# A change to a kernel

A Trainium2 kernel in raw Bass. Each change is traced through the code before it is run; then its result is given, and at the end why.

## The inputs

The reference program's inputs, by name, type and shape:

~~~text
x: float32 [3125, 128]
src: int32 [103125]
dst: int32 [103125]
edge_attr_32: float32 [103125, 32]
L0_gnn_Wq: float32 [256, 128]
L0_gnn_bq: float32 [256]
L0_gnn_Wk: float32 [256, 128]
L0_gnn_bk: float32 [256]
L0_gnn_Wv: float32 [256, 128]
L0_gnn_bv: float32 [256]
L0_gnn_We: float32 [256, 32]
L0_gnn_Wskip: float32 [128, 128]
L0_gnn_bskip: float32 [128]
L0_gnn_ln1_g: float32 [128]
L0_gnn_ln1_b: float32 [128]
L0_gnn_W1: float32 [256, 128]
L0_gnn_b1: float32 [256]
L0_gnn_W2: float32 [128, 256]
L0_gnn_b2: float32 [128]
L0_gnn_ln2_g: float32 [128]
L0_gnn_ln2_b: float32 [128]
L1_gnn_W0: float32 [128, 256]
L1_gnn_as0: float32 [4, 64]
L1_gnn_ad0: float32 [4, 64]
L1_gnn_b0: float32 [256]
L1_gnn_W1: float32 [256, 256]
L1_gnn_as1: float32 [4, 64]
L1_gnn_ad1: float32 [4, 64]
L1_gnn_b1: float32 [256]
L1_gnn_W2: float32 [256, 128]
L1_gnn_as2: float32 [4, 32]
L1_gnn_ad2: float32 [4, 32]
L1_gnn_b2: float32 [128]
L2_gnn_base_w_src: float32 [128, 128]
L2_gnn_spline_w_src: float32 [128, 128, 11]
L2_gnn_base_w_dst: float32 [128, 128]
L2_gnn_spline_w_dst: float32 [128, 128, 11]
L2_gnn_double_attn: float32 [1, 4, 32]
L2_gnn_bias: float32 [128]
L2_gnn_prelu_a: float32 []
L3_gnn_Wq: float32 [4, 128, 32]
L3_gnn_Wk: float32 [4, 128, 32]
L3_gnn_Wv: float32 [4, 128, 32]
~~~

## The kernel

This version passes the check below. Parts that the changes do not touch are left out, as marked.

~~~python
from contextlib import ExitStack
import numpy as np
import concourse.bass as bass
from concourse import mybir
F32 = mybir.dt.float32
I32 = mybir.dt.int32
BF16 = mybir.dt.bfloat16
ALU = mybir.AluOpType
ACT = mybir.ActivationFunctionType
X = mybir.AxisListType.X
P = 128
N = 3125
# ... lines 13 to 26 left out
SIZES = [GC] * 34 + [7, 6, 6]
# ... lines 28 to 33 left out
QK = 4
QN = QK * P
RING = 3
OWN_AT = NCH % RING * CT
SLOTS = RING * GC
HALO = GE + 2
EPAIRS = E + 1 + GE + 2
ROW = CT + 2
assert BASE[NCH] == NGR and QN >= -(-NGR // RG) * RG and SHORT == list(range(FULL, NCH)) and SIZES == sorted(SIZES)[::-1]
assert NB % G == 0
class Ctx:
# ... lines 45 to 49 left out
    def sb(self, name, shape, dt=F32, stack=None):
        return (stack or self.keep).enter_context(self.nc.sbuf_tensor(name, shape, dt))
    def dram(self, name, shape, dt=F32):
        return self.nc.dram_tensor(name, shape, dt, kind="Internal").ap()
# ... lines 54 to 64 left out
    def sb(self, name, shape, dt=F32):
        return self.stack.enter_context(self.nc.sbuf_tensor(f"{self.name}_{name}", shape, dt))
# ... lines 67 to 103 left out
def behind(eng, sem, value):
    if not (isinstance(value, int) and value <= 0):
        eng.wait_ge(sem, value)
def bcast(ap, shape, axis):
    return ap.unsqueeze(axis).to_broadcast(shape)
def prepare(c, T, x_in, heads_in, dst_rows, pairs, W, table):
    nc = c.nc
    ph = Phase(c, "prep")
# ... lines 112 to 121 left out
    before = ph.sb("before", [NB, 1])
# ... lines 123 to 129 left out
    S = ph.sb("S", [P, NB + 1])
# ... lines 131 to 162 left out
    with nc.Block() as block:
        @block.gpsimd
        def _(g):
            g.iota(i_col[:], [[P, 1]], base=0, channel_multiplier=1).then_inc(s("iotas"), 1)
            g.iota(i_blk[:], [[P, 1]], base=0, channel_multiplier=P).then_inc(s("iotas"), 1)
            g.iota(i_row[:], [[1, P]], base=0, channel_multiplier=0).then_inc(s("iotas"), 1)
            g.iota(i_grp[:], [[P, QK]], base=0, channel_multiplier=1).then_inc(s("iotas"), 1)
# ... lines 170 to 175 left out
            g.indirect_dma_start(out=row_i[:], out_offset=None, in_=dst_rows[:, :],
                                 in_offset=bass.IndirectOffsetOnAxis(ap=tile_i[:], axis=0)
                                 ).then_inc(s("row_in"), 16)
            g.wait_ge(s("e0i"), 1)
            for k in range(QK):
                g.indirect_dma_start(out=gp[:, k, :, :].rearrange("p e o -> p (e o)"), out_offset=None, in_=pairs[:, :],
                                     in_offset=bass.IndirectOffsetOnAxis(ap=e0i[:, k:k + 1], axis=0)
                                     ).then_inc(s("edges_in"), 16)
        @block.sync
        def _(sp):
# ... lines 186 to 194 left out
            rows = d_pen.rearrange("(k q u) e -> u q k e", k=QK, u=2)
            for u in range(2):
                sp.dma_start(rows[u], penf[:, :, u * P:u * P + P + 1]).then_inc(s("pen_out"), 16)
# ... lines 198 to 238 left out
        def _(v):
# ... lines 240 to 243 left out
            v.memset(T.one[:], 1.0)
# ... lines 245 to 248 left out
            v.tensor_copy(T.iota[:], i_row[:])
# ... lines 250 to 282 left out
            ch.link(v.scalar_tensor_tensor(e0[:], qid[:], float(GE), e0r[:], ALU.mult, ALU.add))
            ch.link(v.tensor_scalar(e0[:], e0[:], float(E), None, ALU.min))
            v.tensor_copy(e0i[:], e0[:]).then_inc(s("e0i"), 1)
            v.tensor_scalar(blk128[:], blk1[:], -1.0, float(P), ALU.add, ALU.mult)
            v.tensor_scalar(meta[:, :, 0], blk1[:], -1.0, None, ALU.add).then_inc(s("meta"), 1)
            ch.link(v.tensor_copy(meta[:, :, 1], e0[:]))
            v.nop(nofuse=True).then_inc(s("meta"), 1)
            in_ch = Chain(v, s("dve_in"))
            v.wait_ge(s("x_in"), 32)
            v.wait_ge(s("weights_in"), 48)
            node_in.vector(v, in_ch, 0)
            v.wait_ge(s("edges_in"), QK * 16)
            ch.link(v.tensor_copy(dstf[:], gp[:, :, :, 1]))
            v.tensor_tensor(relf[:], dstf[:, :, 1:GE + 1], bcast(blk128[:], [P, QK, GE], 2), ALU.subtract
                            ).then_inc(s("relf"), 1)
            v.wait_ge(s("relf"), 1)
            v.tensor_scalar(rel_b[:], relf[:], 255.0, None, ALU.min).then_inc(s("rel_b"), 1)
            v.tensor_copy(srcf[:], gp[:, :, 1:GE + 1, 0]).then_inc(s("srcf"), 1)
            ch.link(v.tensor_tensor(newf[:], dstf[:, :, 1:GE + 2], dstf[:, :, 0:GE + 1], ALU.not_equal))
            v.tensor_scalar(penf[:], newf[:], LOW, None, ALU.mult).then_inc(s("penf"), 1)
            v.tensor_scalar(later, newf[:, :, 0:GE], 0.0, NEG, ALU.is_equal, ALU.mult).then_inc(s("later"), 1)
            v.wait_ge(s("penf"), 1)
            for u in range(2):
                v.tensor_reduce(meta[:, :, 2 + u], penf[:, :, u * P:u * P + P], X, ALU.min).then_inc(s("meta"), 1)
                v.tensor_reduce(meta[:, :, 4 + u], penf[:, :, u * P + 1:u * P + P + 1], X, ALU.min
                                ).then_inc(s("meta"), 1)
            for n, tab in enumerate((T.rel, T.src, T.flag)):
                for u in range(2):
                    v.wait_ge(s("cols_ps"), 2 * n + u + 1)
                    v.tensor_copy(cols(tab[:], u), pt[:, 5 + (2 * n + u) % 3, :]).then_inc(s("cols"), 1)
            node_in.vector(v, in_ch, 1)
            v.wait_ge(s("cols"), 6)
            for k in SHORT:
                v.tensor_copy(firsts[:, 0, k:k + 1], T.rel[0:1, 2 * BASE[k]:2 * BASE[k] + 1])
            v.tensor_copy(firsts[:, 0, 0:FULL], T.rel[0:1, 0:FULL * CT].rearrange("p (c t) -> p c t", t=CT)[:, :, 0]
                          ).then_inc(s("firsts"), 1)
            v.wait_ge(s("meta_in"), 16)
            v.tensor_copy(T.blk[:], meta_row[:, :, 0])
            v.tensor_copy(T.e0[:], meta_row[:, :, 1])
            for k in SHORT:
                v.tensor_copy(firsts[:, 1, k:k + 1], meta_row[:, BASE[k]:BASE[k] + 1, 0])
            v.tensor_copy(firsts[:, 1, 0:FULL], meta_row[:, 0:BASE[FULL], 0].rearrange("p (c g) -> p c g", g=GC)[:, :, 0]
                          ).then_inc(s("firsts"), 1)
            for d in range(2):
                at = 1 - d
                whole = meta_row[:, 0:BASE[FULL], 2 + 2 * d:4 + 2 * d].rearrange("p (c g) o -> p c g o", g=GC)
                v.tensor_copy(T.pent[:, 0:FULL, d, at:CT + at].rearrange("p c (g u) -> p c g u", u=2), whole)
                for k in SHORT:
                    n = 2 * SIZES[k]
                    v.tensor_copy(T.pent[:, k, d, at:n + at].rearrange("p (g u) -> p g u", u=2),
                                  meta_row[:, BASE[k]:BASE[k + 1], 2 + 2 * d:4 + 2 * d])
                    v.memset(T.pent[:, k, d, n + at:CT + at], 0.0)
            v.wait_ge(s("firsts_ps"), 2)
            v.tensor_copy(T.first[:], pt[:, 6, 0:NCH])
            v.tensor_scalar(T.chosen[:], pt[:, 5, 0:NCH], T.pid[:], None, ALU.is_equal).then_inc(s("chosen"), 1)
            for i in range(2, NG):
                node_in.vector(v, in_ch, i)
        @block.scalar
        def _(a):
            for i in range(NG):
                node_in.scalar(a, i)
            a.wait_ge(s("h_out"), 16 * NG)
    ph.close()
def message_pass(c, T, name, kind, H, C, W, F, table, nd, acc, attr=None, att=None, ring=None, own_to=None):
    nc = c.nc
    ph = Phase(c, name)
    s = ph.sem
    gat, conv, dot, gatv2 = [kind == k for k in ("gat", "conv", "dot", "gatv2")]
    HT = H * ROW
# ... lines 352 to 360 stand in the diff
    lg = ph.sb("lg", [P, RING if conv else 1, HT])
    shrink = ph.sb("shrink", [P, H])
    ex_ps = ph.ps("ex_ps", [P, 4 if conv else EXB, 512])
    sc_ps = ph.ps("sc_ps", [P, SCB, 512])
    mx_ps = ph.ps("mx_ps", [P, 512])
    if not conv:
        off = ph.sb("off", [P, 2, 2, P], BF16)
    if gatv2:
        z = ph.sb("z", [P, 2, 2, F])
        raw = ph.sb("raw", [P, H * CT])
        inval = ph.sb("inval", [P, CT])
        top1 = ph.sb("top1", [P, 1])
        most = ph.sb("most", [1, 4])
        delta = ph.sb("delta", [1, 2])
    else:
        low = ph.sb("low", [P, HT])
        shrink_log = ph.sb("shrink_log", [P, H])
        fwd, bwd, whole = [ph.sb(n, [HT, P]) for n in ("fwd", "bwd", "whole")]
        runs = ph.sb("runs", [1, 2, HT + 1])
        into = ph.sb("into", [HT, 2])
        delta = ph.sb("delta", [1, H])
        passes = ph.sb("passes", [1, 2, HT])
        pen = ph.sb("pen", [HT, P + 1])
        V_T, ROWS, INTO, WHOLE, DELTA = 0, P, 352, 360, 480
        row_of = lambda d: mx_ps[0:1, ROWS + d * HT:ROWS + (d + 1) * HT]
    by_head = lambda ap: ap.rearrange("p (h t) -> p h t", h=H)
    tiles_of = lambda ap: by_head(ap)[:, :, 0:CT]
    if gat:
        ex_sum = ph.sb("ex_sum", [P, CT, 8])
        sums = ph.sb("sums", [P, HT])
        leaky = ph.sb("leaky", [P, HT])
        own = ph.sb("own", [P, HT])
        low_own = ph.sb("low_own", [P, HT])
    if not gatv2:
        p_sb = ph.sb("p_sb", [P, RING, HT])
    if dot:
        spare = T.flag[:]
        prod = spare[:, 0:4 * P].rearrange("p (b u f) -> p b u f", b=2, u=2)
        raw = spare[:, 4 * P:4 * P + HT]
    if conv:
        junk = ph.sb("junk", [P, 2, H, W])
        msgs = ph.sb("msgs", [P, 2, 2, F])
    tiles_in = lambda ap, ct: by_head(ap)[:, :, 0:ct]
    def steps(eng, step):
        for i in range(NCH + 2):
            step(i, i % RING, i // RING, i < NCH, 0 < i <= NCH, i > 1, i > 2)
    with nc.Block() as block:
        @block.gpsimd
        def _(gp):
            for ch in range(NCH):
                r = ch % RING
                gp.wait_ge(s("ix"), ch + 1)
                for g in range(SIZES[ch]):
                    if ch >= RING:
                        gp.wait_ge(s("scat"), BASE[ch - RING] + g + 1)
                    gp.nop(nofuse=True)
                    for u in range(2):
                        t = 2 * g + u
                        width = P if conv else W
                        gp.indirect_dma_start(out=ring[:, r, t, 0:width], out_offset=None, in_=table[:, :],
                                              in_offset=bass.IndirectOffsetOnAxis(ap=ixb[:, r, t:t + 1], axis=0)
                                              ).then_inc(s(f"got{r * GC + g}"), 16)
        @block.sync
        def _(sp):
            def landed(ch):
                for g in range(SIZES[ch]):
                    sp.wait_ge(s(f"got{ch % RING * GC + g}"), 32 * (ch // RING) + 32)
                sp.nop(nofuse=True).then_inc(s("chunk_in"), 1)
            def numbers(k):
                behind(sp, s("ohT"), RG * (k - RB + 1))
                sp.dma_start(rel_row[:, k % RB].rearrange("p g e -> p (g e)"),
                             T.d_rel[RG * k:RG * (k + 1), :].rearrange("g e -> (g e)").partition_broadcast(P)
                             ).then_inc(s(f"rel_in{k % RB}"), 16)
            def attributes(ch, r, g):
                n = BASE[ch] + g
                first = sp.value_load(T.e0[0:1, bass.ds(n, 1)], min_val=0, max_val=E)
                if ch >= RING:
                    sp.wait_ge(s("scat"), BASE[ch - RING] + g + 1)
                sp.dma_start(ring[:, r, 2 * g:2 * g + 2, P:P + 32],
                             attr[bass.ds(first, GE), :].rearrange("(u p) f -> p u f", p=P)
                             ).then_inc(s(f"attr_in{r * GC + g}"), 16)
            def own_rows(i, to):
                sp.dma_start(to[:, i * G:(i + 1) * G, :], rows_of(table, i)).then_inc(s("own_in"), 16)
            for ch in range(NCH):
                for g in range(SIZES[ch]):
                    if (BASE[ch] + g) % RG == 0:
                        numbers((BASE[ch] + g) // RG)
                    if conv:
                        attributes(ch, ch % RING, g)
                if gat and ch:
                    landed(ch - 1)
                if ch == RING and own_to is not None:
                    for i in range(NG):
                        own_rows(i, own_to)
            if gat:
                landed(NCH - 1)
            if kept is not None:
                for i in range(NG):
                    sp.wait_ge(s("scat"), BASE[NCH - RING + ((i + 1) * G - 1) // CT + 1])
                    own_rows(i, kept[:, OWN_AT:])
            if gat:
                sp.wait_ge(s("own_in"), 16 * NG)
            for b in range(RB):
                sp.wait_ge(s(f"rel_in{b}"), 16 * len(range(b, -(-NGR // RG), RB)))
            if conv:
                for b in range(SLOTS):
                    uses = [ch for ch in range(b // GC, NCH, RING) if SIZES[ch] > b % GC]
                    sp.wait_ge(s(f"attr_in{b}"), 16 * len(uses))
        @block.vector
        def _(v):
            mc = Chain(v, s("dve_max"), {"gat": 5, "dot": 2, "conv": 2, "gatv2": 6}[kind])
# ... lines 472 to 478 stand in the diff
                n = BASE[i] + g
                if conv and at == 0:
                    v.wait_ge(s(f"got{r * GC + g}"), 32 * use + 32)
                    v.wait_ge(s(f"attr_in{r * GC + g}"), 16 * use + 16)
                    behind(v, s("logits"), 2 * n)
                    for u in range(2):
                        t = 2 * g + u
                        v.wait_ge(s("ex"), 2 * n + u + 1)
                        for h in range(H):
                            last = v.scalar_tensor_tensor(junk[:, u, h, :], ring[:, r, t, :], 1.0,
                                                          ex_ps[:, 2 * (n % 2) + u, h * W:(h + 1) * W], ALU.mult, ALU.mult,
                                                          accum_out=lg[:, r, h * ROW + t:h * ROW + t + 1])
                        last.then_inc(s("logits"), 1)
                if dot:
                    val = prod[:, n % 2]
                    if at == 0:
                        v.wait_ge(s(f"got{r * GC + g}"), 32 * use + 32)
                        v.wait_ge(s("ex"), n + 1)
                        behind(v, s("logits"), n - 1)
                        v.nop(nofuse=True)
                        v.tensor_tensor(val, ring[:, r, 2 * g:2 * g + 2, 0:P],
                                        ex_ps[:, n % EXB, 0:2 * P].rearrange("p (u f) -> p u f", u=2), ALU.mult
                                        ).then_inc(s("prod"), 1)
                    if at == 1:
                        if g == 0:
                            behind(v, s("by_v"), i)
                        v.wait_ge(s("prod"), n + 1)
                        v.tensor_reduce(tiles_of(raw).rearrange("p h t -> p t h")[:, 2 * g:2 * g + 2, :],
                                        val.rearrange("p u (h c) -> p u h c", h=H), X, ALU.add).then_inc(s("logits"), 1)
                if gatv2:
                    val = z[:, n % 2].rearrange("p u (h c) -> p u h c", h=H)
                    if at == 0:
                        v.wait_ge(s(f"got{r * GC + g}"), 32 * use + 32)
                        v.wait_ge(s("ex"), n + 1)
                        behind(v, s("logits"), n - 1)
                        v.nop(nofuse=True)
                        v.tensor_tensor(z[:, n % 2], ring[:, r, 2 * g:2 * g + 2, :],
                                        ex_ps[:, n % EXB, 0:2 * F].rearrange("p (u f) -> p u f", u=2), ALU.add
                                        ).then_inc(s("z"), 1)
                    if at == 1:
                        v.wait_ge(s("z"), n + 1)
                        v.scalar_tensor_tensor(val[:, :, :, 0:C], val[:, :, :, 0:C], 0.0,
                                               bcast(att[:].rearrange("p (h c) -> p h c", h=H), [P, 2, H, C], 1),
                                               ALU.max, ALU.mult).then_inc(s("bent"), 1)
                    if at == 2:
                        if g == 0:
                            behind(v, s("by_v"), i)
                        v.wait_ge(s("bent"), n + 1)
                        v.tensor_reduce(raw[:, 2 * g * H:(2 * g + 2) * H].rearrange("p (u h) -> p u h", u=2), val, X, ALU.add
                                        ).then_inc(s("logits"), 1)
            def messages(i, r, g):
                if conv:
                    return
                if g == 0:
                    v.wait_ge(s("p"), (2 if gat else 1) * (i + 1))
                rows = ring[:, r, 2 * g:2 * g + 2, :]
                if gatv2:
                    rows = rows.rearrange("p u (h c) -> p u h c", h=H)
                    val = rows[:, :, :, 0:C]
                    v.tensor_tensor(val, val, rows[:, :, :, C:].to_broadcast([P, 2, H, C]), ALU.mult
                                    ).then_inc(s("msg"), 1)
                    return
                val = rows[:, :, W - F:].rearrange("p u (h c) -> p u h c", h=H)[:, :, :, 0:C + 1]
                w = tiles_of(p_sb[:, r, :]).rearrange("p h t -> p t h")[:, 2 * g:2 * g + 2, :]
                v.tensor_tensor(val, val, bcast(w, [P, 2, H, C + 1], 3), ALU.mult).then_inc(s("msg"), 1)
            def add(i, g):
                m = BASE[i] + g
                block_of = v.value_load(T.blk[0:1, bass.ds(m, 1)], min_val=0, max_val=NB - 1)
                v.wait_ge(s("scat"), m + 1)
                v.nop(nofuse=True)
                v.wait_ge(s("added"), m + SCB)
                here = acc[:, bass.ds(block_of, 1), :].rearrange("p o f -> p (o f)")
                v.tensor_tensor(here, here, sc_ps[:, m % SCB, 0:F], ALU.add).then_inc(s("added"), 1)
            def shrink_sums(ch):
                v.wait_ge(s("shrink"), ch + 1)
                block_of = v.value_load(T.blk[0:1, bass.ds(BASE[ch], 1)], min_val=0, max_val=NB - 1)
                v.nop(nofuse=True)
                v.wait_ge(s("added"), BASE[ch] + SCB)
                if gatv2:
                    here = acc[:, bass.ds(block_of, 1), :].rearrange("p o f -> p (o f)")
                    v.tensor_scalar(here, here, shrink[:, 0:1], None, ALU.mult).then_inc(s("shrunk"), 1)
                else:
                    here = acc[:, bass.ds(block_of, 1), :].rearrange("p o (h c) -> p (o h) c", h=H)
                    v.tensor_tensor(here, here, bcast(shrink[:], [P, H, F // H], 2), ALU.mult).then_inc(s("shrunk"), 1)
                v.wait_ge(s("shrunk"), ch + 1)
            def node_maxima(ch, r, at):
                base = leaky[:] if gat else lg[:, r if conv else 0, :]
                v_T = mx_ps[0:HT, V_T:V_T + P]
                ct = 2 * SIZES[ch]
                if at == -1:
                    mc.begin(ch)
                    if ct < CT:
                        for of in [leaky[:], own[:]] if gat else []:
                            v.memset(by_head(of)[:, :, ct:CT], LOW)
                        v.memset(by_head(lg[:, r if conv else 0, :])[:, :, ct:CT], LOW).then_inc(s("short"), 1)
                        v.wait_ge(s("short"), ch - FULL + 1)
                    if gat:
# ... lines 576 to 589 left out
                        mc.link(v.tensor_tensor(tiles_in(own[:], ct), of[:, 1],
                                                bcast(T.flag[:, bass.ds(2 * BASE[ch], ct)], [P, H, ct], 1), ALU.add))
# ... lines 592 to 620 left out
                if at == 7:
# ... lines 622 to 624 left out
                    if gat:
# ... lines 626 to 629 left out
                if at == 9:
                    v.wait_ge(s("delta_all"), ch + 1)
                    v.nop(nofuse=True)
                    coming = lg[0:1, (r + 1) % RING if conv else 0, :]
                    v.tensor_copy(by_head(coming)[:, :, CT + 1], by_head(runs[:, 0, 0:HT])[:, :, CT])
                    v.tensor_scalar(shrink_log[:], mx_ps[:, DELTA:DELTA + H], 0.0, T.chosen[:, bass.ds(ch, 1)],
                                    ALU.min, ALU.mult).then_inc(s("shrink_log"), 1)
            def all_maximum(ch, at):
                if at == -1:
                    mc.begin(ch)
                    ct = 2 * SIZES[ch]
                    mc.link(v.tensor_scalar(inval[:, 0:ct], T.rel[:, bass.ds(2 * BASE[ch], ct)], P - 0.5, NEG,
                                            ALU.is_gt, ALU.mult))
                    v.wait_ge(s("logits"), BASE[ch + 1])
                    behind(v, s("p"), ch)
# ... lines 645 to 660 left out
            def step(i, r, use, reads, maxima, sums_, before):
                part = lambda at: all_maximum(i - 1, at) if gatv2 else node_maxima(i - 1, (r - 1) % RING, at)
                read = SIZES[i] if reads else 0
                summed = SIZES[i - 2] if sums_ else 0
                if conv and sums_:
# ... lines 666 to 668 left out
                for g in range(GC):
                    if conv and g + 1 < summed:
                        one_hot(i - 2, g + 1)
                    if g < read:
                        logits(i, r, g, use, 0)
                    if g < summed:
                        messages(i - 2, (r + 1) % RING, g)
                    if g < read:
                        logits(i, r, g, use, 1)
                    if g < 2 and before:
                        add(i - 3, SIZES[i - 3] - 2 + g)
                    if 2 <= g < summed:
                        add(i - 2, g - 2)
                    if g < read:
                        logits(i, r, g, use, 2)
                    if maxima:
                        part(g)
                    if g == 1 and sums_:
                        shrink_sums(i - 2)
            if gat:
                v.memset(leaky[:], LOW)
                v.memset(own[:], LOW)
            if not gatv2:
                v.memset(lg[:], LOW)
            v.memset(acc, 0.0).then_inc(s("added"), SCB)
            if conv:
                v.memset(ring[:, :, :, W - 1:W], 1.0)
            if gatv2:
                v.memset(most[:], LOW).then_inc(s("blank"), 1)
            else:
                v.memset(runs[:], LOW).then_inc(s("blank"), 1)
            v.wait_ge(s("blank"), 1)
            steps(v, step)
            add(NCH - 1, SIZES[NCH - 1] - 2)
            add(NCH - 1, SIZES[NCH - 1] - 1)
            v.wait_ge(s("added"), NGR + SCB)
        @block.tensor
        def _(pe):
            def expand(i, r, g, use):
                n = BASE[i] + g
                block_of = pe.value_load(T.blk[0:1, bass.ds(n, 1)], min_val=0, max_val=NB - 1)
                mine = nd[:, bass.ds(block_of, 1), :].rearrange("p o w -> p (o w)")
                pe.wait_ge(s("ohT"), n + 1)
                pe.nop(nofuse=True)
                if gat:
                    for u in range(2):
                        t = 2 * g + u
                        at = t % 12 * 24
                        last = pe.matmul(ex_ps[:, t // 12, at:at + 24], ohT[:, n % OHB, u, :], mine, start=True, stop=True)
                    last.then_inc(s("ex"), 1)
                if dot or gatv2:
                    behind(pe, s("prod" if dot else "z"), n - EXB + 1)
                    pe.nop(nofuse=True)
                    width = P if dot else F
                    for u in range(2):
                        last = pe.matmul(ex_ps[:, n % EXB, u * width:(u + 1) * width], ohT[:, n % OHB, u, :],
                                         mine[:, 0:width], start=True, stop=True)
                    last.then_inc(s("ex"), 1)
                if conv:
                    for u in range(2):
                        behind(pe, s("logits"), 2 * n - 3 + u)
                        pe.nop(nofuse=True)
                        pe.matmul(ex_ps[:, 2 * (n % 2) + u, 0:F], ohT[:, n % OHB, u, :], mine, start=True, stop=True
                                  ).then_inc(s("ex"), 1)
            def scatter(i, r, g):
                m = BASE[i] + g
                pe.wait_ge(s("oh"), m + 1)
                pe.wait_ge(s("msg"), m + 1)
                pe.wait_ge(s("added"), m + 1)
# ... lines 738 to 744 stand in the diff
                    if conv:
                        pe.wait_ge(s("logits"), 2 * BASE[ch + 1])
                        if ch >= FULL:
                            pe.wait_ge(s("short"), ch - FULL + 1)
                    else:
                        pe.wait_ge(s("by_v"), ch + 1)
                    behind(pe, s("shrink_log"), ch)
                    pe.nop(nofuse=True)
                    pe.transpose(mx_ps[0:HT, V_T:V_T + P], lg[:, r if conv else 0, :], T.ident[:]).then_inc(s("v_T"), 1)
                if at == 2:
                    pe.wait_ge(s("ends"), 2 * ch + 2)
                    pe.nop(nofuse=True)
                    pe.transpose(row_of(0), fwd[:, P - 1:P], T.turn[0:HT, 0:HT])
                    pe.transpose(row_of(1), bwd[:, 0:1], T.ident[0:HT, 0:HT]).then_inc(s("rows_T"), 1)
                if at == 4:
                    pe.wait_ge(s("runs"), 2 * ch + 2)
                    pe.nop(nofuse=True)
                    pe.transpose(mx_ps[0:HT, INTO:INTO + 1], runs[:, 0, 0:HT], T.ident[0:1, 0:1])
                    pe.transpose(mx_ps[0:HT, INTO + 1:INTO + 2], runs[:, 1, 1:HT + 1], T.ident[0:1, 0:1]
                                 ).then_inc(s("into_T"), 1)
                if at == 6:
                    pe.wait_ge(s("whole"), ch + 1)
                    pe.nop(nofuse=True)
                    pe.transpose(mx_ps[:, WHOLE:WHOLE + HT], whole[:], T.ident[0:HT, 0:HT]).then_inc(s("whole_T"), 1)
                if at == 8:
                    pe.wait_ge(s("delta"), ch + 1)
                    pe.nop(nofuse=True)
                    pe.matmul(mx_ps[:, DELTA:DELTA + H], T.ones[:], delta[:], start=True, stop=True
                              ).then_inc(s("delta_all"), 1)
            def all_maximum(ch, at):
                if at == 0:
                    pe.wait_ge(s("by_v"), ch + 1)
                    pe.nop(nofuse=True)
                    pe.transpose(mx_ps[0:1, 0:P], top1[:], T.ident[:]).then_inc(s("v_T"), 1)
                if at == 2:
                    pe.wait_ge(s("delta"), ch + 1)
                    pe.nop(nofuse=True)
                    pe.matmul(mx_ps[:, P:P + 2], T.ones[:], delta[:], start=True, stop=True).then_inc(s("delta_all"), 1)
            def step(i, r, use, reads, maxima, sums_, before):
                read = SIZES[i] if reads else 0
                summed = SIZES[i - 2] if sums_ else 0
# ... lines 786 to 802 stand in the diff
            def turned_one_hot(i, g):
                n = BASE[i] + g
                if n % RG == 0:
                    a.wait_ge(s(f"rel_in{n // RG % RB}"), 16 * (n // RG // RB) + 16)
                a.nop(nofuse=True)
                a.activation(offT[:, n % 2, :], rel_row[:, n // RG % RB, n % RG, :], ACT.Abs, bias=T.pid[:],
                             scale=-1.0).then_inc(s("offT"), 1)
            def one_hot(m):
                for u in range(2):
                    last = a.activation(off[:, m % 2, u, :], T.iota[:], ACT.Abs, bias=T.rel[:, bass.ds(m * 2 + u, 1)],
                                        scale=-1.0)
                last.then_inc(s("off"), 1)
            def one_hots(i, g, reads, sums_):
                n, m = BASE[i] + g if reads else None, BASE[i - 2] + g if sums_ else None
                if reads:
                    turned_one_hot(i, g)
                if sums_ and not conv:
                    one_hot(m)
                if reads:
                    a.wait_ge(s("offT"), n + 1)
                    behind(a, s("ex"), (2 if conv else 1) * (n - OHB + 1))
                    a.nop(nofuse=True)
                    a.activation(ohT[:, n % OHB].rearrange("p u e -> p (u e)"), offT[:, n % 2, :], ACT.Relu, bias=T.one[:],
# ... lines 826 to 834 stand in the diff
                    a.wait_ge(s("p"), i + 1)
                behind(a, s("scat"), m - 1)
                a.nop(nofuse=True)
                for u in range(2):
                    t = 2 * g + u
                    for h in range(H):
                        last = a.activation(msgs[:, m % 2, u, h * W:(h + 1) * W], ring[:, r, t, :], ACT.Copy,
                                            scale=p_sb[:, r, h * ROW + t:h * ROW + t + 1])
                last.then_inc(s("msg"), 1)
            def indices(ch, r):
                a.copy(ixb[:, r, 0:2 * SIZES[ch]], T.src[:, bass.ds(2 * BASE[ch], 2 * SIZES[ch])]).then_inc(s("ix"), 1)
            def tile_passes(ch):
                a.copy(pen[:], T.pen[0:HT, bass.ds(ch, 1), :].rearrange("p o e -> p (o e)")).then_inc(s("passes"), 1)
                a.copy(passes[:].rearrange("p d (h t) -> p d h t", h=H),
                       T.pent[:, bass.ds(ch, 1), :, :].rearrange("p o d t -> p (o d) t").unsqueeze(2)
                       .to_broadcast([1, 2, H, ROW])).then_inc(s("passes"), 1)
            def weights(ch, r):
                ct = 2 * SIZES[ch]
                if gat:
                    a.wait_ge(s("low"), 2 * ch + 1)
                    a.nop(nofuse=True)
                    q_at = ring[:, r, 0:ct, :].rearrange("p t (h c) -> p h t c", h=H)[:, :, :, C + 1]
                    a.activation(q_at, tiles_in(low_own[:], ct), ACT.Exp).then_inc(s("p"), 1)
                    a.wait_ge(s("low"), 2 * ch + 2)
                else:
                    a.wait_ge(s("low"), ch + 1)
                a.nop(nofuse=True)
                if gatv2:
                    a.activation(ring[:, r, 0:ct, :].rearrange("p t (h c) -> p t h c", h=H)[:, :, :, C],
                                 lg[:, 0, 0:H * ct].rearrange("p (t h) -> p t h", h=H), ACT.Exp,
                                 bias=T.level[:, ch, 0:1]).then_inc(s("p"), 1)
                    a.activation(shrink[:, 0:1], T.level[:, ch, 1:2], ACT.Exp).then_inc(s("shrink"), 1)
                else:
                    a.activation(p_sb[:, r, :], low[:], ACT.Exp).then_inc(s("p"), 1)
                if ch + RING < NCH:
                    indices(ch + RING, r)
                if not gatv2:
                    tile_passes(ch + 1)
            def shrinks(ch):
                a.wait_ge(s("shrink_log"), ch + 1)
                a.nop(nofuse=True)
                a.activation(shrink[:], shrink_log[:], ACT.Exp).then_inc(s("shrink"), 1)
            def step(i, r, use, reads, maxima, sums_, before):
                read = SIZES[i] if reads else 0
                summed = SIZES[i - 2] if sums_ else 0
                for g in range(GC):
                    one_hots(i, g, g < read, g < summed)
                    if conv and g < summed:
                        messages(i - 2, (r + 1) % RING, g)
                    if maxima and g == (5 if gatv2 else 9):
                        weights(i - 1, (r - 1) % RING)
                    if maxima and g == 11 and not gatv2:
                        shrinks(i - 1)
            for r in range(RING):
                indices(r, r)
            if not gatv2:
                tile_passes(0)
            steps(a, step)
    ph.close()
LN_EPS = 1e-5
class Dense:
    def __init__(self, c, T, name, acc=None, ph=None, pt=None):
        self.c, self.T, self.nc = c, T, c.nc
        self.ph = ph or Phase(c, name)
        self.s, self.sb = self.ph.sem, self.ph.sb
        self.pt = self.ph.ps("pt", [P, 8, 512]) if pt is None else pt
        self.small = self.sb("small", [P, 3, G])
        self.cen = self.sb("cen", [P, G, P])
        self.stats = self.sb("stats", [P, G, 6])
        self.mv = self.sb("mv", [P, G, 2])
        self.acc = acc
    def group(self, ap, i):
        return ap[:, bass.ds(i * G, G)]
# ... lines 908 to 936 left out
def rows_of(table, i, n=G):
    return table[bass.ds(i * (G * P), n * P), :].rearrange("(b p) w -> p b w", p=P)
# ... lines 939 to 941 left out
        self.T, self.W, self.s, self.pt, self.table = T, W, ph.sem, pt, table
        sb = ph.sb
# ... lines 944 to 1015 left out
def node_after_conv(c, T, W, acc, table):
    H, C, HC = 2, 160, 256
    ph = Phase(c, "conv_out")
    s, sb = ph.sem, ph.sb
# ... lines 1020 to 1039 left out
    rows = sb("rows", [P, G, 4, 66])
# ... lines 1041 to 1045 left out
    with c.nc.Block() as block:
# ... lines 1047 to 1056 left out
        def _(sp):
# ... lines 1058 to 1062 left out
            for i in range(NG):
                sp.wait_ge(s("rows"), i + 1)
                sp.dma_start(rows_of(table, i), rows[:].rearrange("p g h c -> p g (h c)")).then_inc(s("rows_out"), 16)
            sp.wait_ge(s("rows_out"), 16 * NG)
        @block.vector
        def _(v):
# ... lines 1069 to 1123 left out
            v.memset(rows[:, :, :, 64], 1.0)
            v.memset(att[:, :, 66], 1.0).then_inc(s("one"), 1)
            v.wait_ge(s("one"), 1)
# ... lines 1127 to 1141 left out
        def _(pe):
            def turn_sums(i):
                pe.wait_ge(s("agg"), i + 1)
                reuse(pe, s("up"), i)
                behind(pe, s("rows"), i - 1)
# ... lines 1147 to 1172 left out
            def way_down(i):
                pe.wait_ge(s("f1"), i + 1)
                behind(pe, s("rows"), i)
# ... lines 1176 to 1210 left out
        def _(a):
# ... lines 1212 to 1219 left out
            def next_h(i):
                a.wait_ge(s("shift3"), i + 1)
                for j in range(G):
                    last = a.activation(h[:, j, :], T.xs[:, i * G + j, :], ACT.Relu, bias=shift3[:, j:j + 1],
                                        scale=std[:, 2, j:j + 1])
                last.then_inc(s("h"), 1)
            def take_up(i):
                a.wait_ge(s("up_ps"), i + 1)
                for m in range(2):
                    a.activation(up[:, m, 0:4, :], pt[:, m, :].rearrange("p (g n) -> p g n", g=4), ACT.Identity,
                                 bias=w["b1"][:, m:m + 1])
                    last = a.activation(up[:, m, 4, :], pt[:, 2, m * P:(m + 1) * P], ACT.Identity, bias=w["b1"][:, m:m + 1])
                last.then_inc(s("up"), 1)
            def take_rows(i):
# ... lines 1234 to 1236 left out
                a.copy(rows[:, :, :, 65], pt[:, 3:8, HC:HC + 4])
                a.copy(rows[:, :, :, 0:64], pt[:, 3:8, 0:HC].rearrange("p g (h c) -> p g h c", h=4)).then_inc(s("rows"), 1)
            a.wait_ge(s("one"), 1)
# ... lines 1240 to 1267 left out
def node_between_gats(c, T, W, name, bias_n, w_n, as_n, ad_n, HC, acc, ring, table):
    H, C = 4, 64
    CO = HC // H
    ph = Phase(c, name)
    s, sb = ph.sem, ph.sb
# ... lines 1273 to 1275 left out
    bias = sb("bias", [P, 2])
# ... lines 1277 to 1280 left out
    front, back = [ring[:, k, :].rearrange("p t w -> p (t w)") for k in (slice(0, OWN_AT), slice(OWN_AT + NB, RING * CT))]
# ... lines 1282 to 1285 left out
    rows = back[:, n_hT:n_hT + n_rows].rearrange("p (b g h c) -> p b g h c", b=2, g=G, h=H)
# ... lines 1287 to 1289 left out
    with c.nc.Block() as block:
        @block.sync
        def _(sp):
# ... lines 1293 to 1295 left out
            sp.dma_start(bias[:], W[bias_n]).then_inc(s("bias_in"), 16)
            for i in range(NG):
                sp.wait_ge(s("rows"), i + 1)
                sp.dma_start(rows_of(table, i), rows[:, i % 2].rearrange("p g h c -> p g (h c)")
# ... lines 1300 to 1303 left out
        def _(gp):
            for i in range(NG):
                mine = own[:, blocks(i), :].rearrange("p g (h c) -> p g h c", h=H)
                behind(gp, s("o"), i - 1)
# ... lines 1308 to 1311 left out
        def _(v):
            ch = Chain(v, s("dve"))
            ch.begin(0)
            def divided(i):
# ... lines 1316 to 1320 left out
                behind(v, s("hT_ps"), i - 1)
                v.tensor_tensor(o[:, i % 2].rearrange("p g (h c) -> p g h c", h=H), here[:, :, :, 0:C],
                                bcast(rden[:], [P, G, H, C], 3), ALU.mult).then_inc(s("o"), 1)
            for m in range(2):
                last = v.memset(rows[:, m, :, :, CO], 1.0)
            last.then_inc(s("one"), 1)
# ... lines 1327 to 1334 left out
        def _(pe):
# ... lines 1336 to 1343 left out
            def project(i):
                pe.wait_ge(s("hT"), i + 1)
                reuse(pe, s("rows"), i)
# ... lines 1347 to 1357 left out
        def _(a):
            def take_turned(i):
                a.wait_ge(s("hT_ps"), i + 1)
                behind(a, s("xp_ps"), i - 1)
                for m in range(2):
                    a.activation(hT[:, i % 2, m, 0:4, :], pt[:, 5 + m, :].rearrange("p (g n) -> p g n", g=4), ACT.Relu,
                                 bias=bias[:, m:m + 1])
                    last = a.activation(hT[:, i % 2, m, 4, :], pt[:, 7, m * P:(m + 1) * P], ACT.Relu, bias=bias[:, m:m + 1])
                last.then_inc(s("hT"), 1)
            def take_rows(i):
# ... lines 1368 to 1370 left out
                a.copy(rows[:, i % 2, :, :, CO + 1], pt[:, 0:G, HC:HC + 4])
                a.copy(rows[:, i % 2, :, :, 0:CO], pt[:, 0:G, 0:HC].rearrange("p g (h c) -> p g h c", h=H)
                       ).then_inc(s("rows"), 1)
            a.wait_ge(s("one"), 1)
# ... lines 1375 to 1393 left out
def node_kan(c, T, W, acc, own, table, att):
    H, C = 4, 32
    HC = H * (C + 1)
    ph = Phase(c, "kan")
    s, sb = ph.sem, ph.sb
# ... lines 1399 to 1418 left out
    rows = sb("rows", [P, G, HC])
    blocks = lambda i: slice(i * G, (i + 1) * G)
    with c.nc.Block() as block:
        @block.sync
        def _(sp):
# ... lines 1424 to 1426 left out
            for i in range(NG):
                sp.wait_ge(s("both"), i + 1)
                sp.dma_start(rows_of(table, i), rows[:]).then_inc(s("both_out"), 16)
# ... lines 1430 to 1448 left out
        def _(v):
# ... lines 1450 to 1479 left out
            def nearer(n):
                v.wait_ge(s("near2"), n + 1)
                behind(v, s("cube1"), n - 1)
# ... lines 1483 to 1486 left out
            def splines(n):
                v.wait_ge(s("cube1"), n + 1)
                v.wait_ge(s("cube2"), n + 1)
                behind(v, s("block_ps"), n - 2)
# ... lines 1491 to 1540 left out
        def _(a):
            ch = Chain(a, s("act"))
            ch.begin(0)
            def next_h(i):
                a.wait_ge(s("shift"), i + 1)
                for j in range(G):
                    last = a.activation(T.hs[:, i * G + j, :], T.xs[:, i * G + j, :], ACT.Relu, bias=shift[:, j:j + 1],
                                        scale=std[:, j:j + 1])
# ... lines 1549 to 1552 left out
            def features(i):
# ... lines 1554 to 1558 left out
                a.activation(ex[:], hT[:], ACT.Exp, scale=-1.0).then_inc(s("ex"), 1)
                for b in range(BASES):
                    last = a.activation(far[:, b, :], hT[:], ACT.Abs, bias=knots[:, b:b + 1], scale=1.0 / STEP)
                ch.link(last)
            def squares(n):
                j = n % G
                behind(a, s("splines"), n - 2)
                ch.link(a.activation(near2[:, n % 3], far[:, :, j * P:(j + 1) * P], ACT.Relu, bias=two[:], scale=-1.0))
                a.nop(nofuse=True).then_inc(s("near2"), 1)
                a.activation(cube2[:, n % 3], near2[:, n % 3], ACT.Square, scale=6.0 ** -0.5).then_inc(s("square2"), 1)
                a.wait_ge(s("near1"), n + 1)
                a.activation(cube1[:, n % 2], near1[:, n % 2], ACT.Square, scale=(4.0 / 6.0) ** 0.5).then_inc(s("square1"), 1)
            def results(i):
# ... lines 1572 to 1574 left out
                a.copy(rows[:], pt[:, 0:G, 0:HC]).then_inc(s("both"), 1)
# ... lines 1576 to 1591 left out
def node_after_kan(c, T, W, acc, table):
    H, C = 4, 32
# ... lines 1594 to 1596 left out
    bias = d.sb("bias", [P, P])
# ... lines 1598 to 1613 left out
    rows = d.sb("rows", [P, 2, G, P + H * (C + 1)])
    val = rows[:, :, :, P:].rearrange("p b g (h c) -> p b g h c", h=H)
    with c.nc.Block() as block:
        @block.sync
        def _(sp):
            sp.dma_start(w[:], W["L3_w"]).then_inc(s("weights_in"), 16)
            sp.dma_start(bias[:], W["L2_bias"].partition_broadcast(P)).then_inc(s("weights_in"), 16)
            sp.dma_start(slope[:], W["L2_prelu_a"].partition_broadcast(P)).then_inc(s("weights_in"), 16)
            for i in range(NG):
                sp.wait_ge(s("qvk"), i + 1)
                sp.dma_start(rows_of(table, i), rows[:, i % 2]).then_inc(s(f"qvk_out{i % 2}"), 16)
# ... lines 1625 to 1627 left out
        def _(v):
            ch = Chain(v, s("dve"))
            ch.begin(0)
            for b in range(2):
                v.memset(val[:, b, :, :, C], 1.0).then_inc(s("one"), 1)
            ch.link(v.tensor_tensor(reached[:], bcast(T.first[:], [P, NB, NCH], 1),
                                    bcast(T.iota[:, 0:NB], [P, NB, NCH], 2), ALU.is_gt))
# ... lines 1635 to 1644 left out
            for i in range(NG):
# ... lines 1646 to 1649 left out
                ch.link(v.tensor_tensor(o3[:], o2[:], bcast(bias[:], [P, G, P], 1), ALU.add))
# ... lines 1651 to 1671 left out
        def _(a):
            a.wait_ge(s("one"), 2)
# ... lines 1674 to 1676 left out
            for i in range(NG):
# ... lines 1678 to 1682 left out
                behind(a, s(f"qvk_out{i % 2}"), 16 * (i // 2))
                a.copy(d.group(T.nd, i)[:, :, 0:P], pt[:, 0:G, 2 * P:3 * P])
                a.copy(val[:, i % 2, :, :, 0:C], pt[:, 0:G, P:2 * P].rearrange("p g (h c) -> p g h c", h=H))
                a.copy(rows[:, i % 2, :, 0:P], pt[:, 0:G, 0:P]).then_inc(s("qvk"), 1)
    d.ph.close()
def node_out(c, T, acc, out):
    H, C = 4, 32
    ph = Phase(c, "out")
# ... lines 1691 to 1716 left out
def build(nc, A, out):
    c = Ctx(nc)
    T = Tables()
    T.ident = c.sb("ident", [P, P])
    T.ones = c.sb("ones", [1, P])
    T.iota = c.sb("iota", [P, P])
    T.turn = c.sb("turn", [4 * ROW, 4 * ROW])
    T.pid = c.sb("pid", [P, 1])
    T.one = c.sb("one", [P, 1])
    T.xs = c.sb("xs", [P, NB, P])
    T.hs = c.sb("hs", [P, NB, P])
    T.src = c.sb("src", [P, 2 * QN], I32)
    T.rel = c.sb("rel", [P, 2 * QN])
    T.flag = c.sb("flag", [P, 2 * QN])
    T.blk = c.sb("blk", [1, QN], I32)
    T.e0 = c.sb("e0", [1, QN], I32)
    T.chosen = c.sb("chosen", [P, NCH])
    T.first = c.sb("first", [P, NCH])
    T.level = c.sb("level", [P, NCH, 2])
    T.pen = c.sb("pen", [4 * ROW, NCH + 1, P + 1])
    T.pent = c.sb("pent", [1, NCH + 1, 2, ROW])
    T.nd24 = c.sb("nd24", [P, NB, 24], BF16)
    T.d_rel = c.dram("d_rel", [QN, GE], BF16)
# ... lines 1740 to 1743 left out
    T.nd322 = c.sb("nd322", [P, NB, 322], stack=nodes)
    prepare(c, T, A["x"], A["heads"], A["dst_rows"], A["pairs"], A, tab[128])
    message_pass(c, T, "conv", "conv", 2, 160, 161, 322, tab[128], T.nd322[:], acc[:], attr=A["attr"])
# ... lines 1747 to 1752 left out
    for n, after in (("gat0", ("mid0", "L1_b0", "L1_W1", "L1_as1", "L1_ad1", 256)),
                     ("gat1", ("mid1", "L1_b1", "L1_W2", "L1_as2", "L1_ad2", 128))):
        with ExitStack() as kept:
            ring = c.sb(f"{n}_ring", [P, RING * CT, 264], stack=kept)
            message_pass(c, T, n, "gat", 4, 64, 264, 264, tab[264], T.nd24[:], sums_of(264), ring=ring[:])
            node_between_gats(c, T, A, *after, sums_of(264), ring[:], tab[264 if n == "gat0" else 136])
    spare = acc[:, NB * 136:].rearrange("p (b f) -> p b f", f=136)
    message_pass(c, T, "gat2", "gat", 4, 32, 136, 136, tab[136], T.nd24[:], sums_of(136), own_to=spare)
    T.nd = c.sb("nd", [P, NB, 132])
# ... lines 1762 to 1810 left out
def kernel(**inputs):
# ... lines 1812 to 1815 left out
    A = {k[3:]: nc.dram_tensor(k, v.shape, mybir.dt.from_np(v.dtype), kind="ExternalInput").ap()
         for k, v in arrays.items()}
    out = nc.dram_tensor("out_x", (N, P), F32, kind="ExternalOutput").ap()
    build(nc, A, out)
    return run(nc, [arrays], core_ids=[0]).results[0]["out_x"]
~~~

## The check

Each version is built for the chip and then run in the instruction-level simulator with its race detector on. The run must end, and the outputs must be finite and agree with the reference within bounds. A version can fail by a data race, a semaphore race, a deadlock, NaN or inf, wrong values, a read of memory that it has not written, or a refusal by the build. The simulator fills memory that was never written with NaN and refuses most reads of bytes that still belong to an earlier tile.

## Change 1, to the kernel above

~~~diff
--- before.py
+++ after.py
@@ -352,9 +352,9 @@
     kept = ring
     ring = ph.sb("ring", [P, RING, CT, W]) if kept is None else kept.rearrange("p (r t) w -> p r t w", r=RING)
     rel_row = ph.sb("rel_row", [P, RB, RG, 2 * P], BF16)
-    OHB, OB = {"conv": (2, 4), "gat": (8, 8)}.get(kind, (4, 4))
+    OHB = 2 if conv else 4
     ohT = ph.sb("ohT", [P, OHB, 2, P], BF16 if gat else F32)
-    oh = ph.sb("oh", [P, OB, 2, P])
+    oh = ph.sb("oh", [P, 4, 2, P])
     offT = ph.sb("offT", [P, 2, 2 * P], BF16)
     EXB, SCB = {"gat": (2, 4), "conv": (2, 3), "dot": (3, 3), "gatv2": (3, 3)}[kind]
     ixb = ph.sb("ixb", [P, RING, CT], I32)
@@ -472,7 +472,7 @@
             def one_hot(i, g):
                 m = BASE[i] + g
                 for u in range(2):
-                    last = v.tensor_scalar(oh[:, m % OB, u, :], T.iota[:], T.rel[:, bass.ds(m * 2 + u, 1)], None,
+                    last = v.tensor_scalar(oh[:, m % 4, u, :], T.iota[:], T.rel[:, bass.ds(m * 2 + u, 1)], None,
                                            ALU.is_equal)
                 last.then_inc(s("oh"), 1)
             def logits(i, r, g, use, at):
@@ -738,7 +738,7 @@
                 pe.nop(nofuse=True)
                 for u in range(2):
                     rows = msgs[:, m % 2, u, :] if conv else ring[:, r, 2 * g + u, W - F:W]
-                    last = pe.matmul(sc_ps[:, m % SCB, 0:F], oh[:, m % OB, u, :], rows, start=(u == 0), stop=(u == 1))
+                    last = pe.matmul(sc_ps[:, m % SCB, 0:F], oh[:, m % 4, u, :], rows, start=(u == 0), stop=(u == 1))
                 last.then_inc(s("scat"), 1)
             def node_maxima(ch, r, at):
                 if at == 0:
@@ -786,17 +786,19 @@
                 if reads and not gat:
                     expand(i, r, 0, use)
                 for g in range(GC):
+                    if gat and 0 < g < read:
+                        expand(i, r, g, use)
                     if not gat and g + 1 < read:
                         expand(i, r, g + 1, use)
-                    if g < summed:
-                        scatter(i - 2, (r + 1) % RING, g)
                     if maxima:
                         if gatv2:
                             all_maximum(i - 1, g)
                         else:
                             node_maxima(i - 1, (r - 1) % RING, g)
-                    if gat and g < read:
-                        expand(i, r, g, use)
+                    if g < summed:
+                        scatter(i - 2, (r + 1) % RING, g)
+                    if gat and g == 0 and read:
+                        expand(i, r, 0, use)
             steps(pe, step)
         @block.scalar
         def _(a):
@@ -826,9 +828,9 @@
                                  scale=-1.0).then_inc(s("ohT"), 1)
                 if sums_ and not conv:
                     a.wait_ge(s("off"), m + 1)
-                    behind(a, s("scat"), m - OB + 1)
+                    behind(a, s("scat"), m - 3)
                     a.nop(nofuse=True)
-                    a.activation(oh[:, m % OB], off[:, m % 2], ACT.Relu, bias=T.one[:], scale=-1.0).then_inc(s("oh"), 1)
+                    a.activation(oh[:, m % 4], off[:, m % 2], ACT.Relu, bias=T.one[:], scale=-1.0).then_inc(s("oh"), 1)
             def messages(i, r, g):
                 m = BASE[i] + g
                 if g == 0:
~~~

### Trace

1. The diff, hunk by hunk.
 - Buffers: for gat, `OHB` goes 8→4 and `oh` 8→4 slots. conv keeps 2 and 4; dot and gatv2 keep 4 and 4. `OB` is gone.
 - Vector `one_hot`: index `m % 4`, used by conv.
 - PE `scatter`: reads `oh[:, m % 4, u, :]`.
 - PE `step`: `node_maxima`/`all_maximum` now come before `scatter`. gat's `expand(g)` for g>0 moves to the head of the iteration, and `expand(0)` stays at its end. Touched: `ex_ps`, `mx_ps`, `sc_ps`; `ex`, `scat`, `v_T`, `rows_T`, `into_T`, `whole_T`, `delta_all`.
 - Scalar: `oh` waits for `scat >= m - 3` and indexes `m % 4`.

2. Sizes. `ex_ps` for gat has two banks at `t // 12`, and every bank holds 12 tiles of 24 columns. With GC = 12 and CT = 24, the tiles 0..23 fill both. `SIZES` is 34 twelves, then 7, 6, 6, so FULL = 34 and NCH = 37. Space shrinks.

3. Is the `ohT` slot free with OHB = 4? The wait is `behind(a, s("ex"), n - OHB + 1)`, which is ex >= n-3 for gat. gat increments `ex` once per group, so expands 0..n-4 are complete. Slot n % 4 was last read by expand n-4. For n=4 the wait is 1, expand 0; for n=12 it is 9, expand 8; for n=426 it is 423, expand 422. PE reads with the same `n % OHB`. The slots are covered exactly.

4. Is the `oh` slot free for gat, dot and gatv2? `scat >= m-3` means scatters 0..m-4 are complete, and slot m % 4 was last read by scatter m-4. m=4 waits for 1; m=426 waits for 423. Writer and reader both use `m % 4`. Covered.

5. conv writes `oh` on Vector with no scat wait inside `one_hot`. At trip g it writes index g+1, whose slot belonged to g-3. `add(i - 2, g - 3)` ran on Vector at trip g-1 and waits for `scat >= m + 1` of that group. For g=0, index 1 follows index 9 of a full predecessor chunk, added at g=11 of the previous step; for g=1, index 2 follows index 10, added at g=0. conv had four slots before too. The one_hot at index 0 appears to lie in lines 666 to 668, left out. If they still named `OB` the build would stop, but no printed line shows that.

6. Could gat's earlier `expand` overwrite `ex_ps` while Vector reads chunk i-1? PE order at g=0 is `node_maxima(i-1, 0)`, with `wait_ge(s("by_v"), ch + 1)`, then scatter 0, then `expand(i, r, 0)`. Expand 1 opens the next trip. Thus every expand of chunk i follows the by_v wait. At i=0 there is no reader, and at i=37 `read` is 0. The read and the by_v increment are in left-out lines; step 1 of the loop (i=1) has no scatter in either order, so by_v alone had to guard it there, and it still stands ahead of expand 0.

7. Did the old position of `scatter` supply an ordering that `node_maxima` needs? Old scatter g waited for `msg` of group g, which outside conv is issued on Vector after part(g-1). At g=8 that placed part(7), which presumably reads `mx_ps` at WHOLE, before the PE matmul into the same bank at DELTA. Now PE reaches at=8 after only msg 7, issued before part(7). The remaining guard is `wait_ge(s("delta"), ch + 1)`. The increment of `delta` is left out. At i=1 `summed` is 0, and at i=37 it is SIZES[35]=6, so at both steps at=8 never had a scatter beside it: delta had to cover the bank conflict alone there. The same lines of code emit this wait for every chunk, so the guard carries over. The Trainium skill's PSUM page makes a TensorE write beside a Vector read of one bank and quadrant an error, so this is the place with most at stake.

8. The other stages: at=0 waits by_v (in conv `logits`, and for short chunks `short`) and shrink_log of the previous chunk, at=2 `ends`, at=4 `runs`, at=6 `whole`. Each names a Vector product of the preceding stage, and at=0's `shrink_log` closes the last visible `mx_ps` read. In gatv2, at=2 waits `delta`.

9. Is there a cycle with four slots? Scalar at g=9 issues one_hots 9, needing expand 5 and scatter 5, then `weights(i-1)`, needing `low` from part(7). Vector at part(7) needs PE at=6 and add 5, hence scatter 5. PE gets to at=6 after expand 6, whose ohT Scalar made at g=6, before weights. PE at=8 needs expand 8 (Scalar g=8, again before weights) and delta; Vector even at g=8 needs only add 6, and scatter 7 is already issued. No cycle.

10. Further on: expand 10 waits for Scalar g=10, behind weights, which waits for part(7); that needs only PE at=6. Scalar g=11 builds both one-hots before `shrinks`, which waits for part(9) and so PE at=8. All are earlier in PE's queue.

11. Next step's start: PE at=0 precedes scatter 0. Does by_v need scatter 0? Vector's first add of chunk i-2 is at g=2; the adds at g=0 and 1 belong to chunk i-3, whose scatters were issued in the step before. `shrink_sums` at g=1 waits for `shrink` from Scalar's previous g=11. The visible Vector stages are -1, 7 and 9, interleaved with PE 0..8, and by_v feeds PE 0, so it precedes g=2. No cycle.

12. Scatter's `added >= m+1` with SCB = 4 means add m-4. Scatter 3 needs index 11 of i-3, added at Vector g=1; scatter 4 needs add 0 at g=2, past part(1), which needs PE at=0, already issued.

13. conv under the reorder: PE g has expand g+1, which needs `logits` through group g-1 and Scalar one_hots g+1. Scalar got there through messages g, waiting for `scat >= m-1`, scatter g-2; PE has issued scatter g-1. PE at=8 waits for Vector, which needs add 6 at most. dot and gatv2 expands need prod or z of n-3, equally behind. No cycle.

14. Short chunks: at i=35, read = 6 and summed = 12. BASE keeps n and m contiguous, so n-3 and m-3 still name the previous four. At i=36 summed is 7, and adds 5 and 6 of chunk 34 come from `before` in the next step; scatter 0 of chunk 35 waits for index 3 of chunk 34, added at g=5. It holds.

15. Weighing: the ring sizes match their waits, and no cycle appears. The riskiest access is the at=8 matmul into `mx_ps` beside part(7)'s read, closed by `pe.wait_ge(s("delta"), ch + 1)` as the scatter-free steps require. The left-out lines leave some doubt. The forecast is that the version passes.

Verdict before the run: it passes the check (chance of passing: 88 in 100).

### Result

The version passed the check. It also gave the right result on a Trainium2 chip.

## Why change 1 passed

A near version failed with a data race:

~~~text
PsumBankConflict: PSUM bank conflict (core 0): DVE READ(gat0_ex_ps) and the earlier PE WRITE(gat0_ex_ps) both use PSUM bank 0, partitions 0-31, and nothing orders them: the earlier instruction is PE instruction #2465 and engine DVE is only synchronized with PE instructions through #2463.
Prior Instruction I-59996 :  PE Matmult out=[dt.float32@gat0_ex_ps_set+24:[[1024, 128], [1, 24]]] in=[dt.bfloat16@nd24_set:R[PE_tmp_59993][[600, 128], [1, 24]], dt.bfloat16@gat0_ohT_set+128:[[1024, 128], [1, 128]]] start_tensor_calc=True stop_tensor_calc=True tile_size=(128, 128) tile_position=(0, 0)  update:S[gat0_ex]++1
[cut]
~~~

From that version to this one:

~~~diff
--- before.py
+++ after.py
@@ -787,5 +787,5 @@
                     expand(i, r, 0, use)
                 for g in range(GC):
-                    if gat and g < read:
+                    if gat and 0 < g < read:
                         expand(i, r, g, use)
                     if not gat and g + 1 < read:
@@ -798,4 +798,6 @@
                     if g < summed:
                         scatter(i - 2, (r + 1) % RING, g)
+                    if gat and g == 0 and read:
+                        expand(i, r, 0, use)
             steps(pe, step)
         @block.scalar
~~~

The fragile place is the gat `expand` of group 0, which overwrites bank 0 of `ex_ps` (tiles 0 to 11 at `t // 12`) while Vector may still read the previous chunk's values there.

In this version PE issues, at g = 0, `node_maxima(i - 1, (r - 1) % RING, g)` first. For gat that contains `pe.wait_ge(s("by_v"), ch + 1)`. Then come scatter 0 and, last, `if gat and g == 0 and read: expand(i, r, 0, use)`. The other groups open later trips, so they too follow the wait.

The near version used `if gat and g < read:` at the head of the trip, which put expand 0 before that wait. Its message names a PE write of `gat0_ex_ps` at +24 with width 24, which is t = 1, the second matmul of group 0. It is PE instruction #2465, while DVE was synchronized only through #2463.

The rule comes from the message and agrees with the Trainium skill's PSUM page: TensorE and VectorE must not use one bank and quadrant unordered. Vector's reads and the increment of `by_v` are in left-out lines. The simulator pass and the chip result agree that the wait suffices in this version.

The four-slot rings of gat hold through `behind(a, s("ex"), ... (n - OHB + 1))` and `behind(a, s("scat"), m - 3)`.

The trace in hindsight. The forecast was right. Step 6 decided it: every expand of chunk i comes after the `by_v` wait, group 0 included. The near version's message confirms that this is the weak point, although step 15 ranked the `mx_ps` matmul at stage 8 as riskier.

Steps 6 to 11 rested partly on left-out Vector lines: the `by_v` and `delta` increments, the reads of `ex_ps` and `mx_ps`, and the stage that yields `low`. Step 5 left open the conv one-hot of index 0. The result settles that the build accepts it, and that no race or deadlock arose in this run.

To carry over. When a PSUM write is moved within a loop body, check group 0 separately: a wait inside a neighbouring call may be what orders it after the other engine's reads of the same bank from the previous chunk.
